# A change to a kernel

A Trainium2 kernel in raw Bass. Each change is traced through the code before it is run; then its result is given, and at the end why.

## The reference

~~~python
import numpy as np
import jax
import jax.numpy as jnp
def _softmax(x, axis=-1):
    return jax.nn.softmax(x, axis=axis)
def _gelu(x):
    return jax.nn.gelu(x, approximate=True)
def _silu(x):
    return jax.nn.silu(x)
def _sigmoid(x):
    return jax.nn.sigmoid(x)
def _layernorm(x, axis=-1, eps=1e-05):
    m = jnp.mean(x, axis=axis, keepdims=True)
    v = jnp.var(x, axis=axis, keepdims=True)
    return (x - m) / jnp.sqrt(v + eps)
def _scatter_add(tgt, idx, src, axis=0):
    return tgt.at[idx].add(src)
def _segment_sum(src, seg, n):
    return jax.ops.segment_sum(src, seg, n)
kernel_name = 'mk_adj_preln_d1_adj_r2_e3f1a6'
def setup_inputs(seed: int=0):
    np.random.seed(seed)
    _w = jnp.asarray
    def _rec_inputs():
        import jax
        import jax.numpy as jnp
        _gk = jax.random.key(seed)
        x = 0.5001 + 0.2887 * jax.random.normal(jax.random.fold_in(_gk, 1), (8192, 64), jnp.float32)
        _a = jax.random.bernoulli(jax.random.fold_in(_gk, 2), 0.000244141, (8192, 8192))
        _a = jnp.logical_or(_a, jnp.eye(8192, dtype=bool))
        _af = _a.astype(jnp.float32)
        _af = _af * jax.random.uniform(jax.random.fold_in(_gk, 3), (8192, 8192), jnp.float32, 0.05, 1)
        adj = _af
        return (x, adj)
    x, adj = _rec_inputs()
    def _L0_gnn_setup():
        import jax, jax.numpy as jnp
        import numpy as np
        N = 5000
        DIM = 64
        F_CONST = 1.0
        B_CONST = 0.1
        R_CONST = 0.01
        key = jax.random.key(seed)
        k1, k2 = jax.random.split(key)
        t = jnp.zeros((1,), dtype=jnp.float32)
        x = jax.random.uniform(k1, (N, DIM), dtype=jnp.float32)
        A = jax.random.uniform(k2, (N, N), dtype=jnp.float32)
        return {'t': t, 'x': x, 'A': A}
    _L0_gnn_all = _L0_gnn_setup()
    _L0_gnn_in = {k: v for k, v in _L0_gnn_all.items() if k in ('t',)}
    del _L0_gnn_all
    return {'x': x, 'adj': adj, 'L0_gnn_t': _L0_gnn_in['t']}
def reference(x, adj, L0_gnn_t):
    import jax
    import jax.numpy as jnp
    def _L0_gnn_ref(t, x, A):
        import jax, jax.numpy as jnp
        import numpy as np
        N = 5000
        DIM = 64
        F_CONST = 1.0
        B_CONST = 0.1
        R_CONST = 0.01
        Ax = A @ x
        outer = R_CONST * jnp.sum(x * Ax, axis=1, keepdims=True)
        return F_CONST - B_CONST * x - outer
    h = jnp.maximum(_layernorm(x, axis=-1), 0.0)
    x = x + _L0_gnn_ref(L0_gnn_t, h, adj)
    return x
_drawn_inputs = setup_inputs
def setup_inputs(seed=0):
    import zlib
    import numpy as np
    out = dict(_drawn_inputs(seed))
    spreads = {}
    factors = {}
    for name, (base, spread) in spreads.items():
        noise = np.random.default_rng([zlib.crc32(name.encode()), seed]).standard_normal(out[name].shape)
        drawn = base * np.exp(spread * noise) if base else spread * noise
        out[name] = jnp.asarray(drawn.astype(out[name].dtype))
    for name, factor in factors.items():
        out[name] = (out[name] * factor).astype(out[name].dtype)
    return out
~~~

## The kernel

This version passes the check below.

~~~python
import concourse.bass as bass
from concourse import mybir
from contextlib import ExitStack
def gnn_layer(nc: bass.Bass, x: bass.AP, adj: bass.AP, out: bass.AP):
    fp32 = mybir.dt.float32
    fp32r = mybir.dt.float32r
    i32 = mybir.dt.int32
    ALU = mybir.AluOpType
    ACT = mybir.ActivationFunctionType
    AX = mybir.AxisListType
    F_CONST, B_CONST, R_CONST, EPS = 1.0, 0.1, 0.01, 1e-5
    HI_MASK = -4096
    P = 128
    N, D = x.shape
    R = 8
    NB = N // (P * R)
    NT = NB * R
    SLOTS = 4
    NI = NT // SLOTS
    RB = R // SLOTS
    HC = N // 2
    BANK = 512
    BANKS = 8
    BUFS = [(0, 3), (3, 3), (6, 2)]
    NP = len(BUFS) * N // (BANKS * BANK)
    RP = SLOTS * NP
    def piece_banks(u):
        return BUFS[u % len(BUFS)]
    def piece_columns(u):
        first, n = piece_banks(u)
        return u // len(BUFS) * BANKS * BANK + first * BANK, n * BANK
    NQ = 4
    QB = NB // NQ
    QT = QB * R
    NU = NT // 4
    UQ = NU // NQ
    PARTS = 2
    PT = QT // PARTS
    PU = UQ // PARTS
    TB = 2
    PIECES = [piece_columns(u)[1] for u in range(NP)]
    HALVES = [sum(PIECES[:3]), sum(PIECES[3:])]
    TAIL = [HALVES] * (2 * SLOTS - 1) + [[sum(PIECES[:2]), sum(PIECES[2:4]), PIECES[4], PIECES[5]]]
    TAIL_LOADS = [[(sum(widths[:i]), w) for i, w in enumerate(widths)] for widths in TAIL]
    NW = NT - len(TAIL)
    x_v = x.rearrange("(b p r) d -> p b (r d)", p=P, r=R)
    out_v = out.rearrange("(b p r) d -> p b (r d)", p=P, r=R)
    adj_v = adj.rearrange("(b p r) c -> b r p c", p=P, r=R)
    ctx = ExitStack()
    with ctx:
        def sb(name, shape, dt):
            return ctx.enter_context(nc.sbuf_tensor(name, shape, dt))
        def sem(name):
            return ctx.enter_context(nc.semaphore(name))
        adj_rows = sb("adj_rows", [P, SLOTS, N], fp32)
        hT = sb("hT", [P, N], fp32r)
        weights = sb("weights", [P, 2, 2, P], fp32r)
        base = sb("base", [P, NB, R * D], fp32)
        h = sb("h", [P, NQ, QT, D], fp32)
        hilo = sb("hilo", [P, 2, PT, 2, D], fp32)
        total = sb("total", [P, NQ, QT], fp32)
        squares = sb("squares", [P, NQ, QT], fp32)
        std = sb("std", [P, NQ, QT], fp32)
        rstd = sb("rstd", [P, NQ, QT], fp32)
        newton = sb("newton", [P, NQ, QT], fp32)
        eps = sb("eps", [P, 2], fp32)
        ident = sb("ident", [P, P], fp32)
        partial = sb("partial", [P, NT, NP], fp32)
        unread = sb("unread", [P, NP], fp32)
        outer = sb("outer", [P, R], fp32)
        gram = ctx.enter_context(nc.psum_tensor("gram", [P, BANKS * BANK], fp32))
        def sq(q):
            return gram[:, q % 2 * QT * D:(q % 2 + 1) * QT * D].rearrange("p (t d) -> p t d", d=D)
        def bank(n):
            b = BANKS - TB + n % TB
            return gram[:, b * BANK:(b + 1) * BANK]
        x_loaded = [sem(f"x_loaded{q}") for q in range(NQ)]
        adj_loaded = [sem(f"adj_loaded{s}") for s in range(SLOTS)]
        piece_loaded = [[sem(f"piece_loaded{k}_{j}") for j in range(max(len(TAIL[k]), len(TAIL[k + SLOTS])))]
                        for k in range(SLOTS)]
        ident_zeroed = sem("ident_zeroed")
        ident_ready = sem("ident_ready")
        eps_ready = sem("eps_ready")
        dve_step = sem("dve_step")
        centred = sem("centred")
        squared = sem("squared")
        squares_summed = sem("squares_summed")
        std_ready = sem("std_ready")
        split = sem("split")
        decay_ready = sem("decay_ready")
        base_ready = sem("base_ready")
        transposed = sem("transposed")
        hT_ready = sem("hT_ready")
        weights_ready = sem("weights_ready")
        gram_ready = sem("gram_ready")
        gram_used = sem("gram_used")
        outer_ready = sem("outer_ready")
        out_ready = sem("out_ready")
        last_begun = sem("last_begun")
        last_ready = sem("last_ready")
        stored = sem("stored")
        block = ctx.enter_context(nc.Block())
        @block.sync
        def _(sp):
            def load(b, r, first=0, end=N):
                sp.dma_start(adj_rows[:, r % SLOTS, first:end],
                             adj_v[b, r, :, first:end]).then_inc(adj_loaded[r % SLOTS], 16)
            def slot_used(b, r, pieces):
                sp.wait_ge(gram_used, (b * RB + (r // SLOTS - 1)) * RP + (r % SLOTS * NP + pieces))
            for q in range(NQ):
                sp.dma_start(base[:, q * QB:(q + 1) * QB, :], x_v[:, q * QB:(q + 1) * QB, :]).then_inc(x_loaded[q], 16)
            for r in range(SLOTS):
                load(0, r)
            for r in range(SLOTS, R):
                slot_used(0, r, NP // 2)
                load(0, r, 0, HC)
                slot_used(0, r, NP)
                load(0, r, HC, N)
            with sp.Fori(1, NB - 1) as b:
                for r in range(R):
                    slot_used(b, r, NP)
                    load(b, r)
            for r in range(R):
                slot_used(NB - 1, r, NP)
                t = NT - R + r
                if t < NW:
                    load(NB - 1, r)
                else:
                    for j, (c, w) in enumerate(TAIL_LOADS[t - NW]):
                        sp.dma_start(adj_rows[:, r % SLOTS, c:c + w],
                                     adj_v[NB - 1, r, :, c:c + w]).then_inc(piece_loaded[r % SLOTS][j], 16)
            for b in range(NB - 1):
                sp.wait_ge(out_ready, (b + 1) * R)
                sp.dma_start(out_v[:, b, :], base[:, b, :]).then_inc(stored, 16)
            for first, end in ((0, R - 4), (R - 4, R - 2)):
                sp.wait_ge(out_ready, NT - R + end)
                sp.dma_start(out_v[:, NB - 1, first * D:end * D],
                             base[:, NB - 1, first * D:end * D]).then_inc(stored, 16)
        @block.gpsimd
        def _(pool):
            nc.gpsimd.memset(ident[:, :], 0.0).then_inc(ident_zeroed, 1)
            pool.wait_ge(ident_zeroed, 1)
            nc.gpsimd.affine_select(out=ident[:, :], in_=ident[:, :], compare_op=ALU.not_equal, fill=1.0, base=0,
                                    pattern=[[-1, P]], channel_multiplier=1).then_inc(ident_ready, 1)
            pool.wait_ge(split, PARTS * NQ)
            for q in range(NQ):
                nc.gpsimd.tensor_scalar(h[:, q, :, :], h[:, q, :, :], -B_CONST, F_CONST,
                                        ALU.mult, ALU.add).then_inc(decay_ready, 1)
                pool.wait_ge(decay_ready, q + 1)
                b_q = base[:, q * QB:(q + 1) * QB, :].rearrange("p b (r d) -> p (b r) d", r=R)
                nc.gpsimd.tensor_tensor(b_q, b_q, h[:, q, :, :], ALU.add).then_inc(base_ready, 1)
        @block.vector
        def _(dve):
            steps = [0]
            def chain(ins):
                steps[0] += 1
                ins.then_inc(dve_step, 1)
                dve.wait_ge(dve_step, steps[0])
            def over_features(a):
                return a.unsqueeze(2).to_broadcast([P, QT, D])
            def centre(q):
                x_q = base[:, q * QB:(q + 1) * QB, :].rearrange("p b (r d) -> p (b r) d", r=R)
                dve.wait_ge(x_loaded[q], 16)
                chain(nc.vector.reduce_sum(total[:, q, :], x_q, AX.X))
                nc.vector.scalar_tensor_tensor(out=h[:, q, :, :], in0=over_features(total[:, q, :]), scalar=1.0 / D,
                                               in1=x_q, op0=ALU.mult, op1=ALU.subtract).then_inc(centred, 1)
            def sum_squares(q):
                dve.wait_ge(squared, q + 1)
                nc.vector.reduce_sum(squares[:, q, :], sq(q), AX.X).then_inc(squares_summed, 1)
            def normalise(q):
                dve.wait_ge(std_ready, q + 1)
                dve.wait_ge(squares_summed, q + 1)
                y, t = rstd[:, q, :], newton[:, q, :]
                chain(nc.vector.reciprocal(y, std[:, q, :]))
                chain(nc.vector.scalar_tensor_tensor(out=t, in0=squares[:, q, :], scalar=D * EPS, in1=y,
                                                     op0=ALU.add, op1=ALU.mult))
                chain(nc.vector.scalar_tensor_tensor(out=t, in0=t, scalar=0.5 / D, in1=y, op0=ALU.mult, op1=ALU.mult))
                chain(nc.vector.scalar_tensor_tensor(out=t, in0=t, scalar=1.5, in1=y, op0=ALU.subtract, op1=ALU.mult))
                chain(nc.vector.scalar_tensor_tensor(out=h[:, q, :, :], in0=h[:, q, :, :], scalar=0.0,
                                                     in1=over_features(t), op0=ALU.min, op1=ALU.mult))
                for k in range(PARTS):
                    part = q * PARTS + k
                    if part >= 2:
                        dve.wait_ge(transposed, PU * (part - 1))
                    h_k = h[:, q, k * PT:(k + 1) * PT, :]
                    hi = hilo[:, part % 2, :, 0, :]
                    lo = hilo[:, part % 2, :, 1, :]
                    chain(nc.vector.tensor_single_scalar(hi.bitcast(i32), h_k.bitcast(i32), HI_MASK, ALU.bitwise_and))
                    nc.vector.tensor_tensor(lo, h_k, hi, ALU.subtract).then_inc(split, 1)
            nc.vector.memset(eps[:, :], EPS).then_inc(eps_ready, 1)
            centre(0)
            centre(1)
            sum_squares(0)
            for q in range(NQ):
                if q + 2 < NQ:
                    centre(q + 2)
                if q + 1 < NQ:
                    sum_squares(q + 1)
                normalise(q)
            def sum_columns(k, c, w, accum):
                a = adj_rows[:, k, c:c + w]
                products = gram[:, c % (BANKS * BANK):c % (BANKS * BANK) + w]
                return nc.vector.scalar_tensor_tensor(out=a, in0=a, scalar=-R_CONST, in1=products,
                                                      op0=ALU.mult, op1=ALU.mult, accum_out=accum)
            def sum_row_tile(i, k):
                for u in range(NP):
                    dve.wait_ge(gram_ready, i * RP + (k * NP + u + 1))
                    c, w = piece_columns(u)
                    sum_columns(k, c, w, partial[:, i * SLOTS + k, u:u + 1]).then_inc(gram_used, 1)
            for k in range(SLOTS):
                dve.wait_ge(adj_loaded[k], 16)
                sum_row_tile(0, k)
            with dve.Fori(1, NI - 2) as i:
                for k in range(SLOTS):
                    dve.wait_ge(adj_loaded[k], i * 16 + 32)
                    sum_row_tile(i, k)
            def piece_landed(k, c):
                for j, (first, _) in enumerate(TAIL_LOADS[k]):
                    if first == c:
                        uses = 1 if k < SLOTS or j >= len(TAIL[k - SLOTS]) else 2
                        dve.wait_ge(piece_loaded[k % SLOTS][j], 16 * uses)
            for k in range(len(TAIL)):
                for u in range(NP):
                    c, w = piece_columns(u)
                    piece_landed(k, c)
                    dve.wait_ge(gram_ready, (NW + k) * NP + u + 1)
                    sum_columns(k % SLOTS, c, w, partial[:, NW + k, u:u + 1]).then_inc(gram_used, 1)
            dve.wait_ge(gram_used, NT * NP)
            dve.wait_ge(out_ready, NT)
            y = base[:, NB - 1, (R - 1) * D:R * D]
            last_sum = partial[:, NT - 1, NP - 1:NP].to_broadcast([P, D])
            nc.vector.tensor_tensor(y, last_sum, y, ALU.add).then_inc(last_ready, 1)
        @block.tensor
        def _(pe):
            def gram_piece(k, u):
                c, w = piece_columns(u)
                for s in range(2):
                    for j in range(0, w, BANK):
                        out_j = gram[:, (c + j) % (BANKS * BANK):(c + j) % (BANKS * BANK) + BANK]
                        ins = nc.tensor.matmul(out_j, weights[:, k % 2, s, :], hT[:, c + j:c + j + BANK],
                                               start=(s == 0), stop=(s == 1))
                ins.then_inc(gram_ready, 1)
            def transpose(n):
                part = n // PU
                if n % PU == 0:
                    pe.wait_ge(split, part + 1)
                if n >= TB:
                    pe.wait_ge(hT_ready, n - TB + 1)
                for r in range(4):
                    rows = hilo[:, part % 2, n % PU * 4 + r, :, :].rearrange("p s d -> p (s d)")
                    ins = nc.tensor.transpose(bank(n)[:, r * P:(r + 1) * P], rows, ident[:, :])
                ins.then_inc(transposed, 1)
            pe.wait_ge(ident_ready, 1)
            for n in range(2 * UQ):
                transpose(n)
            pe.wait_ge(squares_summed, NQ)
            pe.wait_ge(weights_ready, 1)
            pe.wait_ge(hT_ready, UQ)
            gram_piece(0, 0)
            for n in range(2 * UQ, 3 * UQ):
                transpose(n)
            pe.wait_ge(hT_ready, 2 * UQ)
            gram_piece(0, 1)
            for n in range(3 * UQ, NU):
                transpose(n)
            pe.wait_ge(hT_ready, NU)
            gram_piece(0, 2)
            def buffer_free(i, m):
                pe.wait_ge(gram_used, i * RP + (m - 2))
            def second_half(i, k):
                for u in range(NP // 2, NP):
                    buffer_free(i, k * NP + u)
                    gram_piece(k, u)
            def first_half(i, k):
                pe.wait_ge(weights_ready, i * SLOTS + (k + 1))
                for u in range(NP // 2):
                    buffer_free(i, k * NP + u)
                    gram_piece(k, u)
            with pe.Fori(0, NI - 1) as i:
                for k in range(SLOTS):
                    second_half(i, k)
                    first_half(i, k + 1)
            for k in range(SLOTS):
                second_half(NI - 1, k)
                if k + 1 < SLOTS:
                    first_half(NI - 1, k + 1)
        @block.scalar
        def _(act):
            def square(q):
                act.wait_ge(centred, q + 1)
                if q >= 2:
                    act.wait_ge(squares_summed, q - 1)
                nc.scalar.activation(sq(q), h[:, q, :, :], ACT.Square).then_inc(squared, 1)
            def root(q):
                act.wait_ge(squares_summed, q + 1)
                nc.scalar.activation(std[:, q, :], squares[:, q, :], ACT.Sqrt, scale=1.0 / D,
                                     bias=eps[:, 0:1]).then_inc(std_ready, 1)
            def take_hT(n):
                act.wait_ge(transposed, n + 1)
                b, first = n * 4 // R, n * 4 % R
                src = bank(n).rearrange("k (r p) -> k p r", r=4)
                dst = hT[:, b * P * R:(b + 1) * P * R].rearrange("k (p r) -> k p r", r=R)[:, :, first:first + 4]
                nc.scalar.copy(dst, src).then_inc(hT_ready, 1)
            def lay_weights(b, r):
                rows = hT[:, :].rearrange("k (b p r) -> k b r p", r=R, p=P)
                nc.scalar.copy(weights[:, r % 2, 0, :], rows[:, b, r, :])
                nc.scalar.copy(weights[0:D, r % 2, 1, :], rows[D:2 * D, b, r, :])
                nc.scalar.copy(weights[D:2 * D, r % 2, 1, :], rows[0:D, b, r, :]).then_inc(weights_ready, 1)
            act.wait_ge(eps_ready, 1)
            nc.scalar.activation(eps[:, 1:2], eps[:, 1:2], ACT.Sqrt)
            square(0)
            square(1)
            root(0)
            square(2)
            root(1)
            for n in range(2):
                take_hT(n)
            square(3)
            for n in range(2, UQ):
                take_hT(n)
            root(2)
            act.wait_ge(hT_ready, UQ)
            lay_weights(0, 0)
            for n in range(UQ, 2 * UQ):
                take_hT(n)
            root(3)
            for n in range(2 * UQ, NU):
                take_hT(n)
            act.wait_ge(hT_ready, NU)
            lay_weights(0, 1)
            def finish(b, r):
                act.wait_ge(gram_used, b * (R * NP) + (r + 1) * NP)
                nc.scalar.activation(unread[:, 0:NP], partial[:, b * R + r, :], ACT.Copy,
                                     accum_out=outer[:, r:r + 1]).then_inc(outer_ready, 1)
                act.wait_ge(outer_ready, b * R + (r + 1))
                y = base[:, b, r * D:(r + 1) * D]
                nc.scalar.activation(y, y, ACT.Identity, bias=outer[:, r:r + 1]).then_inc(out_ready, 1)
            def store(b, first, end):
                act.dma_start(out_v[:, b, first * D:end * D], base[:, b, first * D:end * D]).then_inc(stored, 16)
            def next_weights(b, r):
                act.wait_ge(gram_ready, b * (R * NP) + (r - 1) * NP)
                lay_weights(b, r)
            for r in range(1, R):
                if r == 1:
                    act.wait_ge(base_ready, 1)
                else:
                    next_weights(0, r)
                if r >= 2:
                    finish(0, r - 2)
            act.wait_ge(base_ready, NQ)
            with act.Fori(1, NB) as b:
                for r in range(R):
                    next_weights(b, r)
                    if r < 2:
                        finish(b - 1, r + R - 2)
                    else:
                        finish(b, r - 2)
            finish(NB - 1, R - 2)
            act.wait_ge(out_ready, NT - 1)
            store(NB - 1, R - 2, R - 1)
            y = base[:, NB - 1, (R - 1) * D:R * D]
            act.wait_ge(gram_used, NT * NP - 2)
            nc.scalar.activation(unread[:, 0:NP - 2], partial[:, NT - 1, 0:NP - 2], ACT.Copy,
                                 accum_out=outer[:, R - 1:R]).then_inc(outer_ready, 1)
            act.wait_ge(outer_ready, NT)
            nc.scalar.activation(y, y, ACT.Identity, bias=outer[:, R - 1:R]).then_inc(last_begun, 1)
            act.wait_ge(last_begun, 1)
            act.wait_ge(gram_used, NT * NP - 1)
            nc.scalar.activation(y, y, ACT.Identity, bias=partial[:, NT - 1, NP - 2:NP - 1]).then_inc(out_ready, 1)
            act.wait_ge(last_ready, 1)
            store(NB - 1, R - 1, R)
            act.wait_ge(stored, 16 * (NB + 3))
def kernel(x, adj, L0_gnn_t):
    import numpy as np
    import concourse.bacc as bacc
    from concourse.bass_utils import run_bass_kernel_spmd
    nc = bacc.Bacc("TRN2", target_bir_lowering=False, num_devices=1)
    arrays = {"x": np.ascontiguousarray(x), "adj": np.ascontiguousarray(adj)}
    ins = [nc.dram_tensor(name, a.shape, mybir.dt.from_np(a.dtype), kind="ExternalInput").ap()
           for name, a in arrays.items()]
    out = nc.dram_tensor("out", arrays["x"].shape, mybir.dt.float32, kind="ExternalOutput").ap()
    gnn_layer(nc, *ins, out)
    result = run_bass_kernel_spmd(nc, [arrays], core_ids=[0])
    return result.results[0]["out"]
~~~

## The check

Each version is built for the chip and then run in the instruction-level simulator with its race detector on. The run must end, and the outputs must be finite and agree with the reference within bounds. A version can fail by a data race, a semaphore race, a deadlock, NaN or inf, wrong values, a read of memory that it has not written, or a refusal by the build. The simulator fills memory that was never written with NaN and refuses most reads of bytes that still belong to an earlier tile.

## Change 1, to the kernel above

~~~diff
--- before.py
+++ after.py
@@ -12,7 +12,7 @@
     HI_MASK = -4096
     P = 128
     N, D = x.shape
-    R = 8
+    R = 16
     NB = N // (P * R)
     NT = NB * R
     SLOTS = 4
@@ -111,11 +111,14 @@
                 sp.dma_start(base[:, q * QB:(q + 1) * QB, :], x_v[:, q * QB:(q + 1) * QB, :]).then_inc(x_loaded[q], 16)
             for r in range(SLOTS):
                 load(0, r)
-            for r in range(SLOTS, R):
+            for r in range(SLOTS, 2 * SLOTS):
                 slot_used(0, r, NP // 2)
                 load(0, r, 0, HC)
                 slot_used(0, r, NP)
                 load(0, r, HC, N)
+            for r in range(2 * SLOTS, R):
+                slot_used(0, r, NP)
+                load(0, r)
             with sp.Fori(1, NB - 1) as b:
                 for r in range(R):
                     slot_used(b, r, NP)
~~~

### Trace

1. The hunks.
 - Hunk 1: `R = 8` becomes 16. This alters `NB`, `RB`, `QB`, the three row views, `base`, `outer`, and every wait holding `R`, `RB` or `NB`.
 - Hunk 2: the split-half loads now cover r=4..7, and a new loop issues whole loads for r=8..15. It touches `adj_rows`, `adj_loaded` and waits on `gram_used`.

2. Constants. NB=8192/2048=4, NT=64, NI=16, RB=4, NP=6, RP=24, QB=1, QT=16, NU=16, UQ=4, PT=8, PU=2, NW=56. Only NB, RB and QB differ from R=8 (8, 2, 2). `sq(q)` therefore keeps its 1024 columns, and the PSUM layout is unchanged.

3. Does `adj_loaded` still match the vector waits? Each slot gets 16 in round 0, 32 in round 1 (two halves), then 16 a round. After round i that is 16i+32, exactly `i * 16 + 32`. Trip i=1 needs 48; i=2 needs 64, supplied by the new whole load of r=8..11; i=13 needs 240 = 16+32+12*16. Splitting all of r=4..15 would have broken this, but the new loop does not.

4. Is a slot overwritten early? For r=8, `slot_used(0, r, NP)` waits for (2-1)*24+0+6=30, so tiles 0..4 are consumed, and tile 4 was slot 0's holder. r=15 waits 2*24+18+6=72, tile 11 included. For b=1, r=0 it is (4-1)*24+6=78, tile 12. b=2, r=15: (8+2)*24+24=264, tile 43, replaced by tile 47. Each wait names the previous holder.
 Since the next load waits for that use, and the use waited for the full count, no later DMA can fill an earlier wait. The two halves of round 1 share a semaphore, but 48 needs both.

5. Last block, t=48+r. The branch `if t < NW: load(NB - 1, r)` is now live for r=0..7, tiles 48..55; the `Fori(1, NB - 1)` supplies tiles 16..47. The vector loop ends at i=13, tile 55. Tail r=8..15 gives k=0..7, with r%4 equal to k%4, so `piece_loaded` slots and `uses` agree.

6. Do the row views still agree? Tile t at partition p is row b*2048+p*16+r for x, adj and out. `take_hT` n=3 gives b=0, first=12; n=4 gives b=1, first=0; n=15 gives b=3, first=12. Its destination `(p r)` with r=16 places the same node order, and `lay_weights` reads `(b p r)` back likewise. Four transposes fill 2048 columns: `gram_piece(0, 0)` needs 1536, and the second piece reaches 3072 after eight transposes. Weights of block 0 need only the first 2048, covered by `act.wait_ge(hT_ready, UQ)`.

7. Could `finish` touch `base` before its decay is added? After `base_ready` 1 only quarter 0 is final, and QB=1 makes that block 0. The pre-loop finishes reach r=13 of block 0 only; `act.wait_ge(base_ready, NQ)` precedes the rest. Pool's writes to other quarters are other bytes.

8. Weight reuse: b=1, r=0 waits `gram_ready` 96-6=90, tiles 0..14 complete, and tile 14 used buffer 0. Its laying makes `weights_ready` 17, which PE awaits at i=3 as 3*4+4+1=17. Then `finish(0, 14)` waits `gram_used` 90, and PE can run tile 15 on the other buffer meanwhile, so no cycle arises. The final trip b=3, r=15 runs `finish(3, 13)`, followed by `finish(3, 14)`.

9. Endings. `outer_ready` and `out_ready` reach 63 after tile 62 and 64 after the last tile, matching `NT`. SP stores three blocks plus columns 0..11 (wait 60) and 12..13 (wait 62); ACT stores rows 14 and 15. Seven stores give 112 = 16*(4+3).

10. Space per partition: 131072 + 32768 + 2048 + 16384 + 16384 + 8192 + 1280 + 8 + 512 + 1536 + 24 + 64 = 210272 bytes. The Trainium skill puts the usable amount near 208 KiB on trn2. Only `outer` grew, by 32 bytes, leaving about 2,500.

11. Operands: the `hT` step goes from 8 to 16 elements, still along the partition; size-one b in `base` merges with r cleanly. No engine gains a new kind of operand.

12. Nothing found fails. The riskiest new access is the whole load for r=8..15 into a live slot; `slot_used(0, r, NP)` closes it, and step 3 closes its count. The forecast is a pass.

Verdict before the run: it passes the check (chance of passing: 94 in 100).

### Result

The version passed the check.

## Why change 1 passed

A near version failed with a semaphore race:

~~~text
SemaphoreRace: DVE (I-2167) waits for semaphore $104 adj_loaded0 >= 64, which can be met by SP (I-77) (incremented it to 64) and also by SP (I-79) (incremented it to 80): on hardware the wait may pass after either.
~~~

From that version to this one:

~~~diff
--- before.py
+++ after.py
@@ -112,9 +112,12 @@
             for r in range(SLOTS):
                 load(0, r)
-            for r in range(SLOTS, R):
+            for r in range(SLOTS, 2 * SLOTS):
                 slot_used(0, r, NP // 2)
                 load(0, r, 0, HC)
                 slot_used(0, r, NP)
                 load(0, r, HC, N)
+            for r in range(2 * SLOTS, R):
+                slot_used(0, r, NP)
+                load(0, r)
             with sp.Fori(1, NB - 1) as b:
                 for r in range(R):
~~~

The easiest place to break was the count on `adj_loaded`. The vector loop waits for `i * 16 + 32`, which allows exactly one split round. Round 0 brings each slot to 16, the two halves for r=4..7 bring it to 48, and every later round must add 16 once.

With R=16, `for r in range(SLOTS, R)` would also split r=8..15. The near version did so: slot 0 then goes 16, 48, 64, 80. Trip i=2 waits for 64, and the message shows that value reached by I-77 and 80 by I-79. From the lines these are likely the first and second half of the r=8 load, so the wait could pass with the columns from `HC` on still in flight.

The passing lines split only `range(SLOTS, 2 * SLOTS)` and load r=8..15 whole, so 64 means the whole row has landed. In the kernel before the change R was 8, which made R equal to `2 * SLOTS`; that protected the same loop.

The deciding rule, that an increment which a wait did not count must be ordered after the wait or after the increments it counted, lies behind the message. The Trainium skill's DMA page carries the related hazard for DMAs in flight on one semaphore. `slot_used(0, r, NP)` keeps each new load behind the last read of its slot. The passing version on a chip: not run.

The trace in hindsight. The forecast was right. Step 3 decided it: 16+32+12*16 = 240 equals 13*16+32, and it named splitting r=4..15 throughout as the break, which the near version's message confirms. Step 4 gave the slot order the count depends on; its values 30, 72, 78 and 264 recount correctly. The 210272 bytes, the weight values 90 and 17, and the seven stores worth 112 also recount. No step rested on left-out lines. The pass settles, for the simulator, the doubts on space, on the newly live `if t < NW` branch, and on `base_ready` with `QB` at 1.

To carry over. When a loop bound grows and the loop issues several DMAs per trip on one counted semaphore, recount the total per round against the consumer's wait formula, since that formula may allow only the old number of split rounds.
